# A change to a kernel

A Trainium2 kernel in raw Bass. Each change is traced through the code before it is run; then its result is given, and at the end why.

## The inputs

From the reference program:

~~~python
kernel_name = 'mk_gnn_preln_d2_gnn_r8_e4c010'
~~~

The reference program's inputs, by name, type and shape:

~~~text
x: float32 [2500, 256]
src: int32 [40000]
dst: int32 [40000]
edge_attr_128: float32 [40000, 128]
edge_attr_64: float32 [40000, 64]
L0_gnn_W1: float32 [256, 256]
L0_gnn_att_src1: float32 [4, 64]
L0_gnn_att_dst1: float32 [4, 64]
L0_gnn_b1: float32 [256]
L0_gnn_W2: float32 [256, 256]
L0_gnn_att_src2: float32 [1, 256]
L0_gnn_att_dst2: float32 [1, 256]
L0_gnn_b2: float32 [256]
L1_gnn_W_node: float32 [256, 128]
L1_gnn_b_node: float32 [128]
L1_gnn_W_edge: float32 [128, 128]
L1_gnn_b_edge: float32 [128]
L1_gnn_W_dist: float32 [64, 128]
L1_gnn_b_dist: float32 [128]
L1_gnn_W_comb: float32 [256, 256]
~~~

## The kernel

This version passes the check below. Parts that the changes do not touch are left out, as marked.

~~~python
from contextlib import ExitStack
import concourse.bass as bass
from concourse import mybir
FP32 = mybir.dt.float32
BF16 = mybir.dt.bfloat16
FP8 = mybir.dt.float8e4
U8 = mybir.dt.uint8
I32 = mybir.dt.int32
ALU = mybir.AluOpType
ACT = mybir.ActivationFunctionType
AX_X = mybir.AxisListType.X
P = 128
N, E = 2500, 40000
D = 256
HID = 128
DE, DC = 128, 64
NT = (N + P - 1) // P
NPAD = NT * P
NLAST = N - (NT - 1) * P
TE = 128
ET = (E + TE - 1) // TE
LAST_EDGES = E - (ET - 1) * TE
ER = P
EC = 320
EP = ER * EC
ETP = EP // TE
FULL_ROWS = E // EC
HALF = 64
HALVES = 2 * EC // HALF
KEYS = 4
KEY_ROWS = ETP // KEYS
FULL_KEY_ROWS = (ET - 1) // KEYS
PAD_NODE = NPAD - 1
PAIRS = (ET + 1) // 2
TILES = 2 * PAIRS
# ... lines 36 to 42 stand in the diff
RING = BATCHES * TURN
LANDING = 32
BEHIND = 24
# ... lines 46 to 51 left out
assert all(p * BY_RING[0] >> BY_RING[1] == p // RING and p * BY_MSG[0] >> BY_MSG[1] == p // MSG_RING
# ... lines 53 to 55 left out
GROUP = 4
PAIR = 2
PER_ITER = 2 * GROUP
assert PER_ITER == TURN
FIRST_PART = 160
ATTRS = 2 * 2 * GROUP * 128
NOW_A, NOW_B = 44, 46
NB = 25
NA = N // NB
HOT = NB + NA
# ... lines 66 to 78 left out
def bcast(ap, dims):
    return bass.AP(tensor=ap.tensor, offset=ap.offset, ap=[ap.ap[0], *dims])
# ... lines 81 to 90 left out
class Room:
    def __init__(self, flat):
        self.flat, self.at = flat, 0
        self.size = flat.ap[-1][1]
    def take(self, rows, shape, dt=FP32):
        n = 1
        for d in shape:
            n *= d
        words = -(-n * (1 if dt in (U8, FP8) else 2 if dt == BF16 else 4) // 4)
        assert self.at + words <= self.size, (self.at, words, self.size)
        ap = self.flat[0:rows, self.at:self.at + words]
        self.at += words
        if dt != FP32:
            ap = ap.bitcast(dt)[:, 0:n]
        if len(shape) > 1:
            names = [f"d{i}" for i in range(len(shape))]
            ap = ap.rearrange(f"p ({' '.join(names)}) -> p {' '.join(names)}", **dict(zip(names[1:], shape[1:])))
        return ap
class Kernel:
    def __init__(self, nc, ctx):
        self.nc, self.ctx = nc, ctx
        self.sems = []
    def sb(self, name, shape, dt=FP32, ctx=None):
# ... lines 114 to 116 left out
    def sem(self, name):
        self.sems.append(self.nc.alloc_semaphore(name=name))
        return self.sems[-1]
# ... lines 120 to 128 left out
    k.ident = k.sb("ident", [P, P])
# ... lines 130 to 132 left out
    k.hot = k.sb("hot", [P, EP], U8)
# ... lines 134 to 141 left out
    k.slot = k.sb("slot", [1, STEPS // LIST, LOAD], I32)
# ... lines 143 to 154 left out
    k.w_edge_comb = k.sb("w_edge_comb", [DE, D])
    k.w_comb1 = k.sb("w_comb1", [HID, D])
    k.w_dist = k.sb("w_dist_ext", [DC + 1, HID])
    k.bias3 = k.sb("bias3", [DC + 1, D], BF16)
    k.ones3 = k.sb("ones3", [DC + 1, P], BF16)
    k.ring = k.sb("ring", [P, 2 * RING * ROW])
    k.work = k.sb("work", [P, 3900])
    k.step_ex = k.sb("step_ex", [TE, ETP * 4])
    k.bank = [k.ps(f"bank{i}", [P, 512]) for i in range(8)]
class Rows:
    def __init__(self, k, name, width):
        self.width = width
        self.ring = k.ring[:, 0:2 * RING * width].rearrange("p (s c) -> p s c", c=width)
        self.pairs = k.ring[:, 0:2 * RING * width].rearrange("p (s c) -> p s c", c=2 * width)
        self.landing = [k.sem(f"{name}landing{n}") for n in range(LANDING)]
        self.landed = k.sem(name + "landed")
# ... lines 171 to 181 left out
def prepare_edges(k, block, room, src, dst):
# ... lines 183 to 212 left out
    rows = room.take(P, [NT, TE], I32)
# ... lines 214 to 299 left out
    def _(sp):
# ... lines 301 to 329 left out
        for width, at in ((8, k.spread[4]), (2, k.spread[1])):
            sp.dma_start(at.rearrange("(p j) c -> p (j c)", p=ER).rearrange("p (n j) -> p n j", j=EC),
                         bcast(zeros, [[0, width], [1, EC]])).then_inc(k.zero_out, 16)
        sp.dma_start(k.parts_dram[ET * P:TILES * P, 0:EC], zeros).then_inc(k.zero_out, 16)
        sp.dma_start(k.parts_dram[ET * P:TILES * P, EC:D + HID], zeros[:, 0:D + HID - EC]).then_inc(k.zero_out, 16)
# ... lines 335 to 379 left out
    def early_tables(dve):
# ... lines 381 to 385 left out
        dve.tensor_scalar(k.minus_key[:, :], k.hot_key[:, :], -1.0, None, ALU.mult).then_inc(k.key_ready, 1)
# ... lines 387 to 412 left out
    def _(dve):
# ... lines 414 to 433 left out
        dve.scalar_tensor_tensor(src_f[:, 1, :], src_q, -float(NB), src_i, ALU.mult, ALU.add).then_inc(ab_ready, 1)
# ... lines 435 to 450 left out
    def beside(dve, v):
# ... lines 452 to 465 left out
        elif v == 4:
            link(dve.tensor_reduce(rowflag[:, 1:2], k.stop[:, 1:1 + EC], AX_X, ALU.min))
            dve.tensor_copy(rowflag4, bcast(rowflag, [[1, 2], [0, 4]])).then_inc(flag_ready, 1)
# ... lines 469 to 505 left out
    def find_starts(dve, part):
# ... lines 507 to 512 left out
        elif part == 2:
# ... lines 514 to 517 left out
            dve.scalar_tensor_tensor(k.start_at[:, :], has, float(SKIP), start, ALU.mult, ALU.add).then_inc(k.start_ready, 1)
# ... lines 519 to 522 left out
def at_least(eng, sem, value):
    if not isinstance(value, int) or value > 0:
        eng.wait_ge(sem, value)
def rolled(eng, n, body, by=1):
    body(0)
    if by > 1:
        rounds = (n - 2) // by
        with eng.Fori(0, rounds) as r:
            for i in range(by):
                body(by * r + i + 1)
        for it in range(by * rounds + 1, n):
            body(it)
        return
    with eng.Fori(1, n - 1) as it:
        body(it)
    body(n - 1)
# ... lines 539 to 548 left out
    for it in range(ROLLED, TURNS):
        body(it, it % BATCHES)
def still(v, n):
    return not isinstance(v, int) or v < n
# ... lines 553 to 555 left out
def load_weights(k, block, room, x, w1, att_s1, att_d1, b1, w2, att_s2, att_d2, b2, w_node, b_node, w_edge, b_edge,
                 w_dist, b_dist, w_comb):
    H = att_s1.shape[0]
# ... lines 559 to 568 left out
    preset = k.sem("w_preset")
    w1_in = k.sem("w1_in")
    loaded = k.sem("w_loaded")
    turned = k.sem("w_turned")
    turned_out = k.sem("w_turned_out")
    folded = k.sem("w_folded")
    dve_chain = k.sem("w_chain")
    k.x_in = [k.sem(f"x_in{i}") for i in range(NT // GROUP)]
# ... lines 577 to 581 left out
    def _(act):
        act.wait_ge(preset, 1)
# ... lines 584 to 590 left out
        for n in range(NT // GROUP):
            first, whole = GROUP * n, min(GROUP, NT - 1 - GROUP * n)
            act.dma_start(k.x[:, first:first + whole, :],
                          x[first * P:(first + whole) * P, :].rearrange("(i p) c -> p i c", p=P)
                          ).then_inc(k.x_in[n], 16)
        act.dma_start(k.x[0:NLAST, NT - 1, :], x[(NT - 1) * P:N, :]).then_inc(k.x_in[NT // GROUP - 1], 16)
    def other_weights(act):
# ... lines 598 to 603 left out
        act.dma_start(k.bn[:, :], everywhere(b_node, HID)).then_inc(loaded, 16)
        act.dma_start(k.w_dist[DC:DC + 1, :], b_dist.rearrange("(a n) -> a n", a=1)).then_inc(loaded, 16)
# ... lines 606 to 608 left out
        act.dma_start(k.w_comb1[:, :], w_comb[0:HID, :]).then_inc(loaded, 16)
        act.dma_start(wc2, w_comb[HID:2 * HID, :]).then_inc(loaded, 16)
        act.dma_start(we, w_edge).then_inc(loaded, 16)
        act.dma_start(k.w_dist[0:DC, :], w_dist).then_inc(loaded, 16)
    @block.vector
    def _(dve):
        link = chain(dve, dve_chain)
        links.append(link)
        dve.memset(k.x[:, NT - 1, :], 0.0).then_inc(preset, 1)
# ... lines 618 to 632 left out
    def fold_tensor(pe):
        pe.wait_ge(loaded, 16 * 14)
        pe.transpose(pt, we, k.ident[:, :]).then_inc(turned, 1)
        pe.wait_ge(turned_out, 1)
        pe.matmul(pw, wet, wc2, start=True, stop=True)
        pe.matmul(pb[0:DC + 1, :], bcast(be, [[0, DC + 1]]), wc2, start=True, stop=True).then_inc(folded, 1)
    def fold_vector(dve):
# ... lines 640 to 645 left out
        dve.wait_ge(turned, 1)
        dve.tensor_copy(wet, pt).then_inc(turned_out, 1)
# ... lines 648 to 657 left out
def project_nodes(k, name, block, room, x_in, sums_in, w, heads, table_dram, bias, bias_set=None, x_ready=None,
# ... lines 659 to 661 left out
    table = k.nodes[:, :, 0:cols]
# ... lines 663 to 671 left out
    ps_t = [k.bank[i][:, 0:2 * P].rearrange("p (c n) -> p c n", n=P) for i in range(2)]
# ... lines 673 to 687 left out
    AT_ONCE = 4
    groups = NT // AT_ONCE
    links = []
    def prepare(dve, g):
        for v in range(AT_ONCE * g, AT_ONCE * (g + 1)):
            if x_ready and v % AT_ONCE == 0:
                dve.wait_ge(x_ready[g], 32 if g == groups - 1 else 16)
            if sums_in:
                dve.wait_ge(scaled, v + 1)
            dve.bn_stats(stats[:, v, :], x_in[:, v, :]).then_inc(stat_chain, 1)
# ... lines 698 to 729 left out
    def _(act):
# ... lines 731 to 734 left out
        def body(it):
            for t in range(AT_ONCE):
                v, s = AT_ONCE * it + t, t % 2
                if v + 1 < NT:
                    relu(v + 1, 1 - s)
                act.wait_ge(h_turned, v + 1)
                at_least(act, projected, v - 1)
                act.activation(ht[:, s, :, :], ps_t[s], ACT.Copy).then_inc(ht_ready, 1)
# ... lines 743 to 747 left out
        def body_sums(it):
            for t in range(AT_ONCE):
# ... lines 750 to 753 left out
                act.activation(ht[:, s, 1, :], ps_t[s][:, 1, :], ACT.Relu, bias=k.b1[:, 1:2]).then_inc(ht_ready, 1)
# ... lines 755 to 771 left out
    def _(pe):
        def turn(v, s):
            pe.wait_ge(h_ready, v + 1)
            at_least(pe, ht_ready, v - 1)
            for c in range(2):
                last = pe.transpose(ps_t[s][:, c, :], h[:, s, c * P:(c + 1) * P], k.ident[:, :])
            last.then_inc(h_turned, 1)
# ... lines 779 to 787 left out
        def body(it):
            if middle and it == 2:
                middle(pe)
            for t in range(AT_ONCE):
                v, s = AT_ONCE * it + t, t % 2
                if not isinstance(v, int) or v + 1 < NT:
                    turn(v + 1, 1 - s)
                project(v, s)
# ... lines 796 to 801 left out
    def _(dve):
# ... lines 803 to 808 left out
        def scale(v, s):
# ... lines 810 to 812 left out
            dve.tensor_tensor(h[:, s, :].rearrange("p (h c) -> p h c", h=sums_in), sums,
                              bcast(inv[:, tile, :].rearrange("p a c -> p (a c)"), [[1, sums_in], [0, D // sums_in]]),
                              ALU.mult).then_inc(h_ready, 1)
        if bias_set:
            dve.wait_ge(bias_set, 2)
        if not norm:
            link(dve.reciprocal(inv, x_in.rearrange("p i (h c) -> p i h c", h=sums_in)[:, :, :, D // sums_in]))
            scale(0, 0)
            scale(1, 1)
        def body(it):
            for t in range(AT_ONCE):
                v, s = AT_ONCE * it + t, t % 2
                if not norm and (not isinstance(v, int) or v + 2 < NT):
                    scale(v + 2, s)
                keep(v, s)
                if beside:
                    beside(dve, v)
        if norm:
# ... lines 831 to 833 left out
            for g in range(2, groups):
# ... lines 835 to 837 left out
            for g in range(groups):
                if 0 < g < groups - 1:
                    finish(dve, g + 1)
                body(g)
        else:
            rolled(dve, groups, body)
    return out_ready, alpha_out, stored, 16 * (NT // CH)
def edge_weights(k, name, H, block, room, alpha, table, step_ex, table_dram, rows, gathered, spread_out, attributes,
                 out_ready, alpha_out, stored, all_stored, compare_rest=None, fold=None):
    W = 2 * H
# ... lines 848 to 853 stand in the diff
    ex_rows = k.dram(name + "ex_rows", [ETP, H, TE])
    turns = room.take(P, [2, H * EC])
    sparse = turns.rearrange("p a n -> p (a n)").rearrange("p (j c) -> p j c", c=W)
# ... lines 857 to 859 left out
    parts = room.take(HOT, [3, H, NB], BF16)
# ... lines 861 to 868 left out
    if H == 1:
        start_row_i, start_row = room.take(P, [NT], I32), room.take(P, [NT])
        start_at_row, no_edges = room.take(P, [NT]), room.take(P, [NT])
        row_nodes = room.take(ER, [NT, P])
        ident_b = room.take(P, [P], BF16)
    hot = k.hot[:, :].bitcast(FP8)
    pick = [k.bank[4 + i][:, 0:G * H * NB].rearrange("p (g h b) -> p g h b", g=G, h=H) for i in range(PICKS)]
    F = turns[:, 0, :].rearrange("p (h j) -> p h j", h=H)
    max_rows = turns[:, 1, :].rearrange("p (j h) -> p j h", h=H)
# ... lines 878 to 880 left out
    as_t = free_x[:, (NT - 1) * D - ATTRS:(NT - 1) * D - ATTRS + H * EC].rearrange("p (h j) -> p h j", h=H)
    by_tile = H > 1
    ex_v = (turns.rearrange("p a n -> p (a n)")[0:KEY_ROWS, 0:KEYS * H * TE].rearrange("p (c h q) -> p c h q", c=KEYS, h=H)
            if by_tile else
            free_x[0:VP, H * EC:H * EC + VC * 2 * TE].rearrange("p (c n q) -> p c n q", c=VC, n=2))
    if H == 1:
        at = 1024
        node_rows = free_x[:, at:at + NT * P // 2].bitcast(BF16).rearrange("p (i r) -> p i r", i=NT)
# ... lines 889 to 895 stand in the diff
    ex_ps = ([k.bank[h][:, 0:ETP].rearrange("p (r c) -> p r c", c=KEYS) for h in range(H)] if by_tile else
             [k.bank[0][:, 0:STEPS * 2].rearrange("p (c v n) -> p c v n", c=VC, n=2)])
    def sem(n):
        return k.sem(name + n)
    tab_preset, tab_in, split, rows_read, summed = (sem("tab_preset"), sem("tab_in"), sem("split"), sem("rows_read"),
                                                    sem("summed"))
    first_in, sparse_in = sem("first_in"), sem("sparse_in")
    local_ready, turned, turned_used = sem("local_ready"), sem("turned"), sem("turned_used")
# ... lines 904 to 907 left out
    ex_out, ex_in, ex_turned, dve_chain = sem("ex_out"), sem("ex_in"), sem("ex_turned"), sem("chain")
    if H == 1:
        places_ready, rows_marked, rows_turned = sem("places_ready"), sem("rows_marked"), sem("rows_turned")
        rows_kept, node_picked, node_masked = sem("rows_kept"), sem("node_picked"), sem("node_masked")
    k.ex_used = sem("ex_used")
    def store_halves(eng, n):
        row, at = n // (HALVES // 2), n % (HALVES // 2) * HALF
        tiles = ex_rows.rearrange("(s c) h q -> c s h q", c=HALVES // 2)[n // 2]
        eng.dma_start(tiles[:, :, n % 2 * HALF:(n % 2 + 1) * HALF], ex[row:ER:2, :, at:at + HALF]).then_inc(ex_out, 16)
    @block.sync
    def _(sp):
        sp.wait_ge(alpha_out, 16)
        sp.wait_ge(tab_preset, 1)
        sp.dma_start(tab[NB:HOT, :, :], alpha_dram[0:N, :].rearrange("(a b) h -> a b h", b=NB)).then_inc(tab_in, 16)
        sp.wait_ge(spread_out, 16 * NT)
        sp.dma_start(sparse, spread.rearrange("(p j) c -> p j c", j=EC)).then_inc(sparse_in, 16)
# ... lines 924 to 929 stand in the diff
        if by_tile:
# ... lines 931 to 939 stand in the diff
            pool.iota(places.bitcast(I32), [[1, EC]], base=0, channel_multiplier=0).then_inc(places_ready, 1)
        pool.wait_ge(stored, all_stored)
        if compare_rest:
            pool.wait_ge(k.tile_src_ready, 1)
        for v in range(gathered):
# ... lines 945 to 950 left out
            rows.gather(k, pool, table_dram, v)
        if by_tile:
# ... lines 953 to 958 left out
        if not by_tile:
# ... lines 960 to 966 left out
    def _(act):
        if not by_tile:
            for n in range(NT // 4):
                act.wait_ge(rows_turned, n + 1)
                act.activation(row_nodes[:, 4 * n:4 * n + 4, :], ps_rows[n], ACT.Copy).then_inc(rows_kept, 1)
        act.wait_ge(score_ready, 1)
        act.activation(ex, score, ACT.Exp).then_inc(ex_ready, 1)
# ... lines 974 to 979 stand in the diff
    def _(pe):
        if not by_tile:
            pe.wait_ge(rows_marked, 1)
# ... lines 983 to 988 left out
        for g in range(groups):
# ... lines 990 to 995 left out
            at_least(pe, summed, g + 1 - PICKS)
            for j in range(G):
                columns = hot[0:HOT, (g * G + j) * P:(g * G + j + 1) * P]
                for n in range(3):
                    last = pe.matmul(pick[g % PICKS][:, j, :, :], columns, parts[:, n, :, :], start=n == 0, stop=n == 2)
            last.then_inc(rows_read, 1)
        pe.wait_ge(local_ready, 1)
        pe.matmul(small_r[0:H, 0:ER], local[:, 0, :], k.mirror[:, :], start=True, stop=True).then_inc(turned, 1)
        pe.wait_ge(turned_used, 1)
        pe.matmul(small_r[0:ER, 128:128 + H], across[:, 0, 0:ER], k.ident[0:H, 0:H], start=True,
                  stop=True).then_inc(turned, 1)
        pe.wait_ge(turned_used, 2)
        pe.matmul(small_r[0:ER, 256:256 + H], k.mirror[:, :], carry_r, start=True, stop=True).then_inc(turned, 1)
        pe.wait_ge(local_f_ready, 1)
        pe.matmul(small_f[0:H, 0:ER], local[:, 1, :], k.ident[:, :], start=True, stop=True).then_inc(turned_f, 1)
        pe.wait_ge(turned_f_used, 1)
        pe.matmul(small_f[0:ER, 128:128 + H], across[:, 1, 0:ER], k.ident[0:H, 0:H], start=True,
                  stop=True).then_inc(turned_f, 1)
        if fold:
            fold[0](pe)
# ... lines 1016 to 1024 stand in the diff
            for h in range(H):
# ... lines 1026 to 1036 stand in the diff
        link(dve.tensor_scalar(start_row_i, start_row_i, float(ROW_MUL), None, ALU.mult))
        link(dve.tensor_scalar(start_row_i, start_row_i, ROW_SHIFT, None, ALU.logical_shift_right))
        dve.tensor_scalar(no_edges, k.start_at[:, :], float(SKIP), NEG, ALU.is_ge, ALU.mult)
        dve.scalar_tensor_tensor(start_at_row, start_row_i, -float(EC), k.start_at[:, :], ALU.mult, ALU.add)
        link(dve.tensor_copy(start_row, start_row_i))
        dve.tensor_tensor(node_rows, bcast(k.iota_n[:, :], [[0, NT], [1, P]]), bcast(start_row, [[1, NT], [0, P]]),
                          ALU.is_equal).then_inc(rows_marked, 1)
        dve.wait_ge(places_ready, 1)
        link(dve.tensor_copy(places, places.bitcast(I32)))
# ... lines 1046 to 1052 stand in the diff
                dve.wait_ge(node_masked, i + 1)
                link(dve.tensor_reduce(node_max[:, i - 3:i + 1, 0], picked, AX_X, ALU.add))
        link(dve.tensor_tensor(node_max[:, :, 0], node_max[:, :, 0], no_edges, ALU.add))
    @block.vector
    def _(dve):
# ... lines 1058 to 1063 left out
        link(dve.tensor_scalar(away, k.ident[0:NB, 0:NB], -1.0, -NEG, ALU.add, ALU.mult))
        if compare_rest:
            compare_rest(dve)
        if not by_tile:
# ... lines 1068 to 1070 left out
        for n in range(3):
            once(dve.tensor_copy(parts[:, n, :, :], rest))
            if n < 2:
                once(dve.tensor_tensor(rest, rest, parts[:, n, :, :], ALU.subtract))
        dve.tensor_copy(parts[0:NB, 0, :, :], bcast(away, [[0, H], [1, NB]])).then_inc(split, 1)
        for g in range(groups):
            dve.wait_ge(rows_read, g + 1)
            dve.tensor_reduce(as_t[:, :, g * G:(g + 1) * G].rearrange("p h g -> p g h"), pick[g % PICKS], AX_X,
# ... lines 1079 to 1081 left out
        for c in range(W):
            last = dve.tensor_tensor_scan(full[:, c, :], k.same[:, 0:EC], sparse[:, :, c], first[:, c:c + 1],
                                          ALU.mult, ALU.add)
        link(last)
        dve.wait_ge(summed, groups)
# ... lines 1087 to 1090 left out
        dve.tensor_copy(local[:, 0, :], max_rows[:, 0, :]).then_inc(local_ready, 1)
# ... lines 1092 to 1095 left out
        dve.wait_ge(turned, 1)
# ... lines 1097 to 1099 left out
        dve.wait_ge(turned, 2)
        dve.tensor_copy(carry_r, small_r[0:ER, 128:128 + H]).then_inc(turned_used, 1)
        dve.wait_ge(turned, 3)
        link(dve.tensor_copy(carry[:, 0, :], small_r[0:ER, 256:256 + H]))
        for h in range(H):
            last = dve.scalar_tensor_tensor(max_rows[:, :, h], k.open[:, 1, :], carry[:, 0, h:h + 1],
                                            max_rows[:, :, h], ALU.add, ALU.max)
# ... lines 1107 to 1123 left out
        dve.scalar_tensor_tensor(F, F, SLOPE, F, ALU.mult, ALU.max)
        link(dve.scalar_tensor_tensor(score, score, SLOPE, score, ALU.mult, ALU.max))
        link(dve.tensor_tensor(score, score, F, ALU.subtract))
# ... lines 1127 to 1133 stand in the diff
        link(dve.tensor_tensor(node_max, node_max, alpha[:, :, 0:H], ALU.max))
        dve.tensor_tensor(self_e, alpha[:, :, 0:H], alpha[:, :, H:W], ALU.add)
        link(dve.tensor_tensor(node_max, node_max, alpha[:, :, H:W], ALU.add))
# ... lines 1137 to 1161 stand in the diff
        sp.dma_start(self.sb[0:LAST_EDGES, 0, 1, 0, 0:DC], k.ed[at, :]).then_inc(self.ready[0], 16)
    def load(self, k, sp, n, g):
        at = bass.ds((self.first_tile + GROUP * n) * TE, GROUP * TE)
        sp.dma_start(self.sb[:, g, 0, :, :], k.ea[at, :].rearrange("(t p) c -> p t c", p=TE)
# ... lines 1166 to 1200 stand in the diff
            at_least(sp, turned, GROUP * (n - 1))
            attributes.load(k, sp, n, g)
        def store(n, g):
            sp.wait_ge(parts_ready, PAIR * (n + 1))
# ... lines 1205 to 1214 stand in the diff
                for h in range(2):
# ... lines 1216 to 1222 stand in the diff
            sp.wait_ge(parts_ready, PER_ITER * iters + 1)
            sp.dma_start(k.parts_dram[(ET - 1) * P:ET * P, :], parts[:, 0, 0, :]).then_inc(parts_out[0], 16)
        sp.wait_ge(parts_out[0], 16 * (2 * iters + has_last))
        sp.wait_ge(parts_out[1], 16 * 2 * iters)
        if first_tile > 0:
# ... lines 1228 to 1252 stand in the diff
            if t == 2 * RING - SPARE:
                pool.wait_ge(k.ex_used, 1)
            if t >= 2 * RING and t % 2 == 0:
                pool.wait_ge(summed, t // 2 - RING + NT)
            rows.gather(k, pool, table_dram, t)
        for t in range(TILES - BEHIND, TILES):
# ... lines 1259 to 1288 stand in the diff
                else:
                    need = pe.value_load(k.need[0:1, bass.ds(it, 1), s:s + 1].rearrange("a i s -> a (i s)"), min_val=2,
                                         max_val=TILES)
                    pe.wait_ge(rows.landed, need)
                at_least(pe, added, v + 1 - SUMS)
                pair = rows.pair(slots[s])
                for n in range(2):
# ... lines 1296 to 1312 stand in the diff
            to = acc[:, at, :].rearrange("p a c -> p (a c)")
            dve.tensor_tensor(to, ps[b], to, ALU.add).then_inc(added, 1)
        def body(it, batch):
            before = step_list(dve, regs, k.node_tile_before, it, NT)
            for s in range(TURN):
                v, m = TURN * it + s, s % MSGS
# ... lines 1319 to 1324 stand in the diff
                    if still(v, PAIRS):
                        pair = rows.pair(TURN * batch + s).rearrange("p (x c) -> p x c", c=D // H + 1)
                        weights = step_ex.rearrange("p (v n) h -> p v (n h)", n=2)[:, step, :].rearrange("p a x -> p (a x)")
                        dve.wait_ge(rows.landed, 2 * v + 2)
                        dve.tensor_tensor(pair, pair, bcast(weights, [[1, 2 * H], [0, D // H + 1]]),
                                          ALU.mult).then_inc(msg_ready, 1)
                else:
                    weights = step_ex.rearrange("p (v n) -> p v n", n=2)[:, step, :].rearrange("p a n -> p (a n)")
                    for n in range(2):
                        last = dve.tensor_scalar(onehot[:, m, n, :], k.iota_n[0:TE, :], dst[:, n:n + 1],
                                                 weights[:, n:n + 1], ALU.is_equal, ALU.mult)
                    last.then_inc(onehot_ready, 1)
                if not isinstance(v, int) or v >= SUM_LAG:
                    add(v - SUM_LAG, (s - SUM_LAG) % SUMS, bass.ds(before[s], 1))
                if first_tile > 0 and s == TURN - 1 and (not isinstance(it, int) or 0 < it <= NT):
# ... lines 1340 to 1345 stand in the diff
            add(v, v % SUMS, bass.ds(before[v + SUM_LAG - STEPS], 1))
def attention_layer(k, name, H, x_in, sums_in, w, first_tile, tiles, gathered, inputs=None):
    width = D + H
    table = k.nodes[:, :, 0:width]
    alpha = k.nodes[:, :, width:width + 2 * H]
    table_dram = k.dram(name + "table_dram", [NPAD, width])
    spread_out = k.sem(name + "spread_out")
    early = Room(k.work[:, :])
    with k.nc.Block() as block:
        rows = Rows(k, name, width)
# ... lines 1356 to 1363 left out
        if inputs:
            edges_room = Room(k.ring[:, 0:(2 * RING - SPARE) * ROW])
            weights_room = Room(k.ring[:, (2 * RING - SPARE) * ROW:])
# ... lines 1367 to 1377 left out
            x_ready = k.x_in
        out_ready, alpha_out, stored, all_stored = project_nodes(k, name + "p_", block, early, x_in, sums_in, w, H,
                                                                 table_dram, ones_row, ones_set, x_ready, between,
                                                                 middle, beside, behind)
        @block.gpsimd
        def _(pool):
# ... lines 1384 to 1386 left out
            for i in range(NT):
                pool.wait_ge(out_ready, i + 1)
                pool.indirect_dma_start(k.spread[H], bass.IndirectOffsetOnAxis(ap=k.start_at[:, i:i + 1], axis=0),
# ... lines 1390 to 1400 stand in the diff
    with eng.Fori(0, (ROLLED - 1) // by) as r:
        for i in range(by):
            body(by * r + i + 1)
    for it in range(1 + (ROLLED - 1) // by * by, TURNS):
        body(it)
def edge_network(k, table_dram, out):
    acc = k.nodes[:, :, 0:D]
    HELD = TURN
# ... lines 1409 to 1411 left out
    THIRDS = MSG_RING // TURN
# ... lines 1413 to 1416 left out
    room = Room(k.ring[:, :])
    small = Room(k.work[:, :])
    with k.nc.Block() as block:
        def sem(name):
            return k.sem("e_" + name)
        node = room.take(TE, [HELD, 2, HID])
        parts = room.take(P, [HELD, 2, D + HID])
        msg = room.take(TE, [MSG_RING, 2 * D])
        gated = small.take(TE, [GATED, 2, HID])
        gated_t = small.take(HID, [2, 2, TE])
# ... lines 1427 to 1430 left out
        square = parts.rearrange("p s n c -> p (s n c)")[:, 0:NT * D].rearrange("p (i c) -> p i c", c=D)
        ps_t = [k.bank[i][:, 0:2 * TE].rearrange("p (n q) -> p n q", n=2) for i in range(2)]
# ... lines 1433 to 1437 left out
        turned = sem("turned")
        turned_out = sem("turned_out")
# ... lines 1440 to 1464 left out
            def body(it):
                for s in range(TURN):
                    v = TURN * it + s
                    if isinstance(v, int) and v < HELD:
                        continue
                    if still(v, PAIRS):
                        at_least(sp, z_ready, v + 1 - HELD)
                        load_part(sp, v, s)
# ... lines 1473 to 1500 left out
        def _(act):
            def copy_turned(v, s):
                act.wait_ge(turned, v + 1)
                at_least(act, combined, v - 1)
                act.activation(gated_t[:, s % 2, :, :], ps_t[s % 2], ACT.Copy).then_inc(turned_out, 1)
            def tanh(v, s, slot):
                act.wait_ge(z_ready, v + 1)
                at_least(act, summed, v - MSG_RING + NT)
                act.activation(msg[:, slot, :], z[:, s % 2, :], ACT.Tanh).then_inc(msg_ready, 1)
            def body(it, third):
                for s in range(TURN):
                    v = TURN * it + s
                    if still(v + 1, PAIRS):
                        copy_turned(v + 1, s + 1)
                    if (not isinstance(v, int) or v > 0) and still(v - 1, PAIRS):
                        tanh(v - 1, s + 1, (TURN * third + s - 1) % MSG_RING)
# ... lines 1517 to 1523 left out
            for g in range(FEWS):
                few = slice(FEW * g, FEW * (g + 1))
                act.wait_ge(added, final_after(g) + 1)
                act.activation(square[:, few, :], acc[:, few, :], ACT.Square).then_inc(square_ready, 1)
# ... lines 1528 to 1530 left out
        def _(pe):
            def turn(v, s):
                pe.wait_ge(gated_ready, v + 1)
                at_least(pe, turned_out, v - 1)
                for n in range(2):
                    last = pe.transpose(ps_t[s % 2][:, n, :], gated[:, s % GATED, n, :], k.ident[0:TE, 0:TE])
                last.then_inc(turned, 1)
            def combine(v, s):
                pe.wait_ge(turned_out, v + 1)
# ... lines 1540 to 1544 left out
            def scatter(v, s, slot):
                b = s % SUMS
                pe.wait_ge(msg_ready, v + 1 if still(v, PAIRS) else PAIRS)
# ... lines 1548 to 1558 left out
            def body(it):
                slots = step_list(pe, regs, k.msg_slot, it, MSG_RING)
                for s in range(TURN):
                    v = TURN * it + s
                    if still(v + 1, PAIRS):
                        turn(v + 1, s + 1)
                    if still(v, PAIRS):
                        combine(v, s)
                    if not isinstance(v, int) or v >= PLACE_LAG:
                        scatter(v - PLACE_LAG, (s - PLACE_LAG) % TURN, slots[s])
# ... lines 1569 to 1574 left out
        def _(dve):
            link = chain(dve, dve_chain)
            regs = [dve.alloc_register(f"e_tile{s}") for s in range(LIST)]
            def gate(v, s, it):
# ... lines 1579 to 1582 left out
                dve.tensor_tensor(gated[:, s % GATED, :, :], node[:, r, :, :], parts[0:TE, r, :, D:D + HID],
                                  ALU.mult).then_inc(gated_ready, 1)
# ... lines 1585 to 1590 left out
            def place(v, s):
                at_least(dve, summed, v + 1 - MSGS)
                dst = step_dst[:, bass.ds(v, 1), :].rearrange("p a n -> p (a n)")
                dve.tensor_tensor(onehot[:, s % MSGS, :, :], bcast(k.iota_n[0:TE, :], [[0, 2], [1, P]]),
                                  bcast(dst, [[1, 2], [0, P]]), ALU.is_equal).then_inc(onehot_ready, 1)
# ... lines 1596 to 1600 left out
            def body(it):
                before = step_list(dve, regs, k.node_tile_before, it, NT)
                for s in range(TURN):
                    v = TURN * it + s
                    if still(v + 2, PAIRS):
                        gate(v + 2, s + 2, it + (s + 2) // TURN)
                    if still(v, PAIRS):
                        add_part(v, s)
                    if still(v, PAIRS):
                        place(v, s)
                    if not isinstance(v, int) or v >= SUM_LAG:
                        add(v - SUM_LAG, (s - SUM_LAG) % TURN, bass.ds(before[s], 1))
                    for g in range(FEWS):
                        if isinstance(v, int) and v == final_after(g) + 4:
                            reduce(g)
                        if isinstance(v, int) and v == final_after(g) + 7:
                            finish(g)
# ... lines 1618 to 1655 left out
        k.ea, k.ed, k.x_dram = edge_attr_128, edge_attr_64, x
# ... lines 1657 to 1678 left out
~~~

## The check

Each version is built for the chip and then run in the instruction-level simulator with its race detector on. The run must end, and the outputs must be finite and agree with the reference within bounds. A version can fail by a data race, a semaphore race, a deadlock, NaN or inf, wrong values, a read of memory that it has not written, or a refusal by the build. The simulator fills memory that was never written with NaN and refuses most reads of bytes that still belong to an earlier tile. The race detector takes semaphore waits and drains, with what follows from them, as order. Queue order serves between TensorE's matmuls and transposes, except in the row-tile case below; on another engine it does not order a compute instruction's write after an earlier compute instruction's read, whatever the distance. It also counts as data races, when nothing orders them, two engines on one PSUM bank and 32-partition quadrant, reads included; two matmuls from different row tiles of one tiling mode into one bank and quadrant; and two Pool instructions in which different Q7 cores both read or both write the same 16 partitions, the cores being counted from each operand's start partition. A wait on an engine's compute instruction covers its earlier compute instructions. Most reads of SBUF or PSUM bytes last written under another tensor's name are refused, padding included.

## Change 1, to the kernel above

~~~diff
--- before.py
+++ after.py
@@ -36,7 +36,8 @@
 STEPS = PAIRS + NT - 1
 TURN = 8
 TURNS = STEPS // TURN
-ROLLED = 19
+ROLLED = 17
+AHEAD_A, AHEAD_B = 2, 1
 VC = 2
 VP = STEPS // VC
 BATCHES = 5
@@ -848,6 +849,7 @@
     G = 500 // (H * NB)
     groups = EC // G
     PICKS = 4
+    NODE_PICKS = 2
     alpha_dram = k.alpha_dram[H]
     spread = k.spread[H]
     max_rows_dram = k.dram(name + "max_rows", [EP, H])
@@ -889,7 +891,7 @@
         places = free_x[:, at + NT * P // 2:at + NT * P // 2 + EC]
         picked = free_x[:, (NT - 1) * D - 4 * EC:].rearrange("p (i j) -> p i j", j=EC)
         ps_rows = [k.bank[i][:, 0:4 * P].rearrange("p (i n) -> p i n", i=4) for i in range(5)]
-        ps_node = [k.bank[4 + i][:, 0:EC] for i in range(PICKS)]
+        ps_node = [k.bank[2 + i][:, 0:EC] for i in range(NODE_PICKS)]
     own, own_d = full[:, 0:H, :], full[:, H:W, :]
     score = ex = own
     small_r, small_f = k.bank[0], k.bank[1]
@@ -924,6 +926,12 @@
         if by_tile:
             sp.wait_ge(max_ready, 1)
             sp.dma_start(max_rows_dram.rearrange("(p j) h -> p j h", j=EC), max_rows).then_inc(max_out, 16)
+        def load_ahead():
+            sp.wait_ge(rows_read, groups)
+            for g in range(2):
+                attributes.load(k, sp, g, g)
+        if not by_tile:
+            load_ahead()
         sp.wait_ge(ex_ready, 1)
         for n in range(HALVES // 2):
             store_halves(sp, n)
@@ -931,9 +939,7 @@
             sp.wait_ge(max_out, 16)
             sp.wait_ge(ex_out, 16 * HALVES)
             sp.dma_start(ex_v, ex_rows.rearrange("(p c) h q -> p c h q", c=KEYS)).then_inc(ex_in, 16)
-        sp.wait_ge(rows_read, groups)
-        for g in range(2):
-            attributes.load(k, sp, g, g)
+            load_ahead()
     @block.gpsimd
     def _(pool):
         if not by_tile:
@@ -974,6 +980,7 @@
         act.wait_ge(ex_ready, 1)
         for n in range(HALVES // 2, HALVES):
             store_halves(act, n)
+        attributes.copy_ahead(act)
         act.wait_ge(self_ready, 1)
         act.activation(self_x, self_e, ACT.Exp).then_inc(self_done, 1)
     @block.tensor
@@ -1016,9 +1023,11 @@
         if not by_tile:
             pe.wait_ge(max_ready, 1)
             for i in range(NT):
-                at_least(pe, node_masked, i + 1 - PICKS)
-                pe.matmul(ps_node[i % PICKS], row_nodes[:, i, :], max_rows[:, :, 0], start=True, stop=True
+                at_least(pe, node_masked, i + 1 - NODE_PICKS)
+                pe.matmul(ps_node[i % NODE_PICKS], row_nodes[:, i, :], max_rows[:, :, 0], start=True, stop=True
                           ).then_inc(node_picked, 1)
+                if i % 2 and NT - i < 2 * TURN * attributes.ahead:
+                    attributes.work_ahead(k, pe, TURN * attributes.ahead - (NT - i) // 2 - 1)
         pe.wait_ge(turned_f_used, 2)
         pe.wait_ge(ex_in, 16 if by_tile else 16 * VC)
         if by_tile:
@@ -1026,11 +1035,21 @@
                 for c in range(KEYS):
                     last = pe.transpose(ex_ps[h][:, :, c], ex_v[:, c, h, :], k.ident[0:KEY_ROWS, 0:KEY_ROWS])
                 last.then_inc(ex_turned, 1)
+            for u in range(TURN * attributes.ahead):
+                attributes.work_ahead(k, pe, u)
         else:
             for c in range(VC):
                 for n in range(2):
                     last = pe.transpose(ex_ps[0][:, c, :, n], ex_v[:, c, n, :], k.ident[0:VP, 0:VP])
             last.then_inc(ex_turned, 1)
+    def keep_weights(dve):
+        for h in range(H):
+            dve.wait_ge(ex_turned, h + 1)
+            if by_tile:
+                last = dve.tensor_copy(step_ex[:, :, h], ex_ps[h].rearrange("p r c -> p (r c)"))
+            else:
+                last = dve.tensor_copy(step_ex, ex_ps[h].rearrange("p c v n -> p (c v n)"))
+        last.then_inc(k.ex_used, 1)
     def mark_rows(dve, link):
         link(dve.tensor_scalar(start_row_i, k.start_at[:, :], 6, None, ALU.logical_shift_right))
         dve.tensor_copy(ident_b, k.ident[:, :])
@@ -1046,7 +1065,7 @@
     def pick_nodes(dve, link):
         for i in range(NT):
             dve.wait_ge(node_picked, i + 1)
-            last = dve.scalar_tensor_tensor(picked[:, i % 4, :], places, start_at_row[:, i:i + 1], ps_node[i % PICKS],
+            last = dve.scalar_tensor_tensor(picked[:, i % 4, :], places, start_at_row[:, i:i + 1], ps_node[i % NODE_PICKS],
                                             ALU.is_equal, ALU.mult)
             last.then_inc(node_masked, 1)
             if i % 4 == 3:
@@ -1127,7 +1146,9 @@
         dve.sem_inc(score_ready, 1)
         if fold:
             fold[1](dve)
+        attributes.set_ones(dve)
         if by_tile:
+            keep_weights(dve)
             dve.wait_ge(max_in, 16 * NT)
         else:
             pick_nodes(dve, link)
@@ -1137,25 +1158,35 @@
         dve.scalar_tensor_tensor(node_max, node_max, SLOPE, node_max, ALU.mult, ALU.max)
         link(dve.scalar_tensor_tensor(self_e, self_e, SLOPE, self_e, ALU.mult, ALU.max))
         dve.tensor_tensor(self_e, self_e, node_max, ALU.subtract).then_inc(self_ready, 1)
+        if not by_tile:
+            keep_weights(dve)
         dve.wait_ge(self_done, 1)
         dve.wait_ge(stored, all_stored)
-        for h in range(H):
-            loop = table[:, :, h * (D // H + 1):(h + 1) * (D // H + 1)]
-            dve.tensor_tensor(loop, loop, bcast(self_x[:, :, h], [[H, NT], [0, D // H + 1]]), ALU.mult)
-        for h in range(H):
-            dve.wait_ge(ex_turned, h + 1)
-            if by_tile:
-                last = dve.tensor_copy(step_ex[:, :, h], ex_ps[h].rearrange("p r c -> p (r c)"))
-            else:
-                last = dve.tensor_copy(step_ex, ex_ps[h].rearrange("p c v n -> p (c v n)"))
-        last.then_inc(k.ex_used, 1)
+    def self_loop(dve, i):
+        loop = table[:, i, :].rearrange("p (h c) -> p h c", h=H)
+        dve.tensor_tensor(loop, loop, bcast(self_x[:, i, :], [[1, H], [0, D // H + 1]]), ALU.mult)
+    return self_loop
 class Attributes:
-    def __init__(self, k, name, first_tile):
-        self.first_tile = first_tile
-        room = (k.x[0:TE, 0:NT - 1, :].rearrange("p i c -> p (i c)")[:, (NT - 1) * D - ATTRS:] if first_tile == 0
-                else k.hot[0:TE, 0:4 * ATTRS].bitcast(FP32))
+    def __init__(self, k, name, first_tile, ahead):
+        self.first_tile, self.ahead = first_tile, ahead
+        bytes_of_x = (NT - 1) * D - ATTRS
+        if first_tile == 0:
+            room = k.x[0:TE, 0:NT - 1, :].rearrange("p i c -> p (i c)")[:, bytes_of_x:]
+            products = Room(k.work[:, :])
+        else:
+            room = k.hot[0:TE, 0:4 * ATTRS].bitcast(FP32)
+            products = Room(k.hot[:, 4 * ATTRS:8 * ATTRS].bitcast(FP32))
         self.sb = room.rearrange("p (g n t c) -> p g n t c", g=2, n=2, t=GROUP)
+        self.turned_sb = products.take(DE, [2, 2, P])
+        self.parts = products.take(P, [2, PAIR, D + HID])
+        self.used = products.at
+        self.ps_t = [k.bank[4 + i][:, 0:2 * P].rearrange("p (n c) -> p n c", c=P) for i in range(2)]
+        self.ps_p = [k.bank[6 + i][:, 0:D + HID] for i in range(2)]
         self.ready = [k.sem(f"{name}attrs_in{g}") for g in range(2)]
+        self.preset_zero, self.preset = k.sem(name + "preset_zero"), k.sem(name + "preset")
+        self.turned, self.turned_out = k.sem(name + "turned"), k.sem(name + "turned_out")
+        self.parts_made, self.parts_ready = k.sem(name + "parts_made"), k.sem(name + "parts_ready")
+        self.parts_out = [k.sem(f"{name}parts_out{g}") for g in range(2)]
     def load_last(self, k, sp):
         at = bass.ds((ET - 1) * TE, LAST_EDGES)
         sp.dma_start(self.sb[0:LAST_EDGES, 0, 0, 0, :], k.ea[at, :]).then_inc(self.ready[0], 16)
@@ -1166,35 +1197,77 @@
                      ).then_inc(self.ready[g], 16)
         sp.dma_start(self.sb[:, g, 1, :, 0:DC], k.ed[at, :].rearrange("(t p) c -> p t c", p=TE)
                      ).then_inc(self.ready[g], 16)
-def sum_messages(k, name, H, block, room, table_dram, acc, step_ex, rows, gathered, attributes, first_tile, tiles):
+    def set_ones(self, dve):
+        for n in range(2):
+            dve.memset(self.sb[:, n, 1, :, DC:], 0.0).then_inc(self.preset_zero, 1)
+        dve.wait_ge(self.preset_zero, 2)
+        dve.memset(self.sb[:, 0, 1, :, DC:DC + 1], 1.0).then_inc(self.preset, 1)
+        dve.memset(self.sb[:, 1, 1, :, DC:DC + 1], 1.0).then_inc(self.preset, 1)
+    def turn(self, k, pe, u, j, it):
+        if isinstance(u, int) and u == 0:
+            pe.wait_ge(self.preset, 2)
+        pe.wait_ge(self.ready[j // GROUP], 32 * it + 32)
+        at_least(pe, self.turned_out, u - 1)
+        for n in range(2):
+            last = pe.transpose(self.ps_t[j % 2][:, n, 0:TE], self.sb[:, j // GROUP, n, j % GROUP, :],
+                                k.ident[0:TE, 0:TE])
+        last.then_inc(self.turned, 1)
+    def products(self, k, pe, u, j):
+        pe.wait_ge(self.turned_out, u + 1)
+        at_least(pe, self.parts_ready, u - 1)
+        ea_t, ed_t = self.turned_sb[:, j % 2, 0, :], self.turned_sb[0:DC + 1, j % 2, 1, :]
+        pe.matmul(self.ps_p[j % 2][:, 0:D], k.ones3[:, :], k.bias3[:, :], start=True, stop=False)
+        pe.matmul(self.ps_p[j % 2][:, 0:D], ea_t, k.w_edge_comb[:, :], start=False, stop=True)
+        pe.matmul(self.ps_p[j % 2][:, D:D + HID], ed_t, k.w_dist[:, :], start=True, stop=True
+                  ).then_inc(self.parts_made, 1)
+    def work_ahead(self, k, pe, u):
+        if u == 0:
+            self.turn(k, pe, 0, 0, 0)
+        if u + 1 < TURN * self.ahead:
+            self.turn(k, pe, u + 1, (u + 1) % TURN, (u + 1) // TURN)
+        self.products(k, pe, u, u % TURN)
+    def copy_turned(self, act, u, j):
+        act.wait_ge(self.turned, u + 1)
+        at_least(act, self.parts_made, u - 1)
+        act.activation(self.turned_sb[:, j % 2, :, 0:TE], self.ps_t[j % 2][:, :, 0:TE], ACT.Copy).then_inc(self.turned_out, 1)
+    def copy_parts(self, act, u, j, it):
+        act.wait_ge(self.parts_made, u + 1)
+        slot = j // PAIR % 2
+        if j % PAIR == 0:
+            at_least(act, self.parts_out[slot], 16 * (2 * it + j // GROUP))
+        act.activation(self.parts[:, slot, j % PAIR, :], self.ps_p[j % 2], ACT.Copy).then_inc(self.parts_ready, 1)
+    def copy_turn(self, act, it):
+        for j in range(PER_ITER):
+            self.copy_turned(act, PER_ITER * it + j, j)
+            self.copy_parts(act, PER_ITER * it + j, j, it)
+    def copy_ahead(self, act):
+        n = TURN * self.ahead
+        self.copy_turned(act, 0, 0)
+        for u in range(n):
+            if u + 1 < n:
+                self.copy_turned(act, u + 1, (u + 1) % TURN)
+            self.copy_parts(act, u, u % TURN, u // TURN)
+def sum_messages(k, name, H, block, room, table_dram, acc, step_ex, rows, gathered, attributes, first_tile, tiles,
+                 self_loop):
     cols = D + H
     SUMS = 4
     iters = tiles // PER_ITER
     has_last = tiles % PER_ITER
-    assert has_last in (0, 1) and ROLLED <= iters and iters + has_last < TURNS
+    ahead = attributes.ahead
+    assert has_last in (0, 1) and ROLLED + ahead <= iters and iters + has_last < TURNS
     def sem(n):
         return k.sem(name + n)
     MSGS = 4
     onehot = room.take(TE, [MSGS, 2, P])
     step_dst = k.step_dst[:, :].rearrange("p (v n) -> p v n", n=2)
     ps = [k.bank[i][:, 0:cols] for i in range(SUMS)]
-    attrs = attributes.sb
-    attrs_t = room.take(DE, [2, 2, P])
-    parts = room.take(P, [2, PAIR, D + HID])
-    ps_t = [k.bank[4 + i][:, 0:2 * P].rearrange("p (n c) -> p n c", c=P) for i in range(2)]
-    ps_p = [k.bank[6 + i][:, 0:D + HID] for i in range(2)]
+    parts, parts_ready, parts_out, turned = (attributes.parts, attributes.parts_ready, attributes.parts_out,
+                                             attributes.turned)
     onehot_ready = sem("onehot_ready")
     msg_ready = sem("msg_ready")
     summed = sem("summed_step")
     added = sem("added")
-    preset = sem("preset")
-    preset_zero = sem("preset_zero")
     x_in = sem("x_in")
-    turned = sem("turned")
-    turned_out = sem("turned_out")
-    parts_made = sem("parts_made")
-    parts_ready = sem("parts_ready")
-    parts_out = [sem(f"parts_out{g}") for g in range(2)]
     @block.sync
     def _(sp):
         def load(n, g):
@@ -1205,10 +1278,6 @@
             at = bass.ds((first_tile + PAIR * n) * P, PAIR * P)
             sp.dma_start(k.parts_dram[at, :].rearrange("(t p) c -> p t c", p=P),
                          parts[:, g, :, :]).then_inc(parts_out[g], 16)
-        if first_tile > 0:
-            sp.wait_ge(k.ex_used, 1)
-            sp.dma_start(k.x[:, 0:NT - 1, :], k.x_dram[0:(NT - 1) * P, :].rearrange("(i p) c -> p i c", p=P)
-                         ).then_inc(x_in, 16)
         def body(it):
             for g in range(2):
                 n = 2 * it + g
@@ -1216,7 +1285,14 @@
                     store(2 * n + h, h)
                 if not isinstance(n, int) or n + 2 < 2 * iters:
                     load(n + 2, g)
-        rolled(sp, iters, body)
+        body(0)
+        if first_tile > 0:
+            sp.wait_ge(k.ex_used, 1)
+            sp.dma_start(k.x[:, 0:NT - 1, :], k.x_dram[0:(NT - 1) * P, :].rearrange("(i p) c -> p i c", p=P)
+                         ).then_inc(x_in, 16)
+        with sp.Fori(1, iters - 1) as it:
+            body(it)
+        body(iters - 1)
         if has_last:
             sp.wait_ge(turned, GROUP * (2 * iters - 1))
             attributes.load_last(k, sp)
@@ -1228,25 +1304,12 @@
             sp.wait_ge(x_in, 16)
     @block.scalar
     def _(act):
-        act.wait_ge(k.ex_used, 1)
-        def copy_turned(u, j):
-            act.wait_ge(turned, u + 1)
-            at_least(act, parts_made, u - 1)
-            act.activation(attrs_t[:, j % 2, :, 0:TE], ps_t[j % 2][:, :, 0:TE], ACT.Copy).then_inc(turned_out, 1)
-        def copy_parts(u, j, it):
-            act.wait_ge(parts_made, u + 1)
-            slot = j // PAIR % 2
-            if j % PAIR == 0:
-                at_least(act, parts_out[slot], 16 * (2 * it + j // GROUP))
-            act.activation(parts[:, slot, j % PAIR, :], ps_p[j % 2], ACT.Copy).then_inc(parts_ready, 1)
-        def body(it):
-            for j in range(PER_ITER):
-                copy_turned(PER_ITER * it + j, j)
-                copy_parts(PER_ITER * it + j, j, it)
-        rolled(act, iters, body)
+        with act.Fori(ahead, iters - 1) as it:
+            attributes.copy_turn(act, it)
+        attributes.copy_turn(act, iters - 1)
         if has_last:
-            copy_turned(PER_ITER * iters, 0)
-            copy_parts(PER_ITER * iters, 0, iters)
+            attributes.copy_turned(act, PER_ITER * iters, 0)
+            attributes.copy_parts(act, PER_ITER * iters, 0, iters)
     @block.gpsimd
     def _(pool):
         for t in range(gathered, TILES):
@@ -1259,30 +1322,15 @@
             rows.report(pool, t)
     @block.tensor
     def _(pe):
-        pe.wait_ge(preset, 2)
         pe.wait_ge(k.ex_used, 1)
-        def turn(u, j, it):
-            pe.wait_ge(attributes.ready[j // GROUP], 32 * it + 32)
-            at_least(pe, turned_out, u - 1)
-            for n in range(2):
-                last = pe.transpose(ps_t[j % 2][:, n, 0:TE], attrs[:, j // GROUP, n, j % GROUP, :],
-                                    k.ident[0:TE, 0:TE])
-            last.then_inc(turned, 1)
-        def products(u, j):
-            pe.wait_ge(turned_out, u + 1)
-            at_least(pe, parts_ready, u - 1)
-            ea_t, ed_t = attrs_t[:, j % 2, 0, :], attrs_t[0:DC + 1, j % 2, 1, :]
-            pe.matmul(ps_p[j % 2][:, 0:D], k.ones3[:, :], k.bias3[:, :], start=True, stop=False)
-            pe.matmul(ps_p[j % 2][:, 0:D], ea_t, k.w_edge_comb[:, :], start=False, stop=True)
-            pe.matmul(ps_p[j % 2][:, D:D + HID], ed_t, k.w_dist[:, :], start=True, stop=True
-                      ).then_inc(parts_made, 1)
         slot_regs = [pe.alloc_register(f"{name}slot{s}") for s in range(LIST)]
         def body(it, batch):
             slots = step_list(pe, slot_regs, k.slot, it, RING)
             for s in range(TURN):
                 v, b = TURN * it + s, s % SUMS
-                if still(v, tiles):
-                    turn(v, s, it)
+                u = v + TURN * ahead
+                if still(u, tiles):
+                    attributes.turn(k, pe, u, s, it + ahead)
                 pe.wait_ge(onehot_ready, v + 1)
                 if H > 1:
                     pe.wait_ge(msg_ready, v + 1 if still(v, PAIRS) else PAIRS)
@@ -1296,17 +1344,12 @@
                     last = pe.matmul(ps[b], onehot[:, s % MSGS, n, :], pair[:, n * cols:(n + 1) * cols],
                                      start=n == 0, stop=n == 1)
                 last.then_inc(summed, 1)
-                if still(v, tiles):
-                    products(v, s)
+                if still(u, tiles):
+                    attributes.products(k, pe, u, s)
         rolled_ring(pe, body)
     @block.vector
     def _(dve):
         regs = [dve.alloc_register(f"{name}tile{s}") for s in range(LIST)]
-        for n in range(2):
-            dve.memset(attrs[:, n, 1, :, DC:], 0.0).then_inc(preset_zero, 1)
-        dve.wait_ge(preset_zero, 2)
-        dve.memset(attrs[:, 0, 1, :, DC:DC + 1], 1.0).then_inc(preset, 1)
-        dve.memset(attrs[:, 1, 1, :, DC:DC + 1], 1.0).then_inc(preset, 1)
         def add(v, b, at):
             dve.wait_ge(summed, v + 1)
             at_least(dve, added, v)
@@ -1319,6 +1362,9 @@
                 step = bass.ds(v, 1)
                 dst = step_dst[:, step, :].rearrange("p a n -> p (a n)")
                 at_least(dve, summed, v + 1 - MSGS)
+                if isinstance(v, int) and v < TURN:
+                    for i in range(s * NT // TURN, (s + 1) * NT // TURN):
+                        self_loop(dve, i)
                 if H > 1:
                     dve.tensor_tensor(onehot[:, m, :, :], bcast(k.iota_n[0:TE, :], [[0, 2], [1, P]]),
                                       bcast(dst, [[1, 2], [0, P]]), ALU.is_equal).then_inc(onehot_ready, 1)
@@ -1340,6 +1386,7 @@
                     dve.wait_ge(x_in, 16)
                     x_tile = k.x[:, bass.ds(it - 1, 1), :].rearrange("p a c -> p (a c)")
                     dve.tensor_tensor(x_tile, x_tile, k.b2[:, :], ALU.add)
+        dve.wait_ge(k.ex_used, 1)
         rolled_ring(dve, body)
         before = step_list(dve, regs[0:SUM_LAG], k.node_tile_before, STEPS // LIST, NT)
         for v in range(STEPS - SUM_LAG, STEPS):
@@ -1390,11 +1437,12 @@
                                         alpha[:, i, :], None, bounds_check=EP - 1,
                                         oob_is_err=False).then_inc(spread_out, 16)
         step_ex = k.step_ex[:, :].rearrange("p (t h) -> p t h", h=H) if H > 1 else k.step_ex[:, 0:STEPS * 2]
-        attributes = Attributes(k, name, first_tile)
-        edge_weights(k, name + "w_", H, block, Room(k.work[:, :]), alpha, table, step_ex, table_dram, rows, gathered,
+        attributes = Attributes(k, name + "t_", first_tile, AHEAD_A if first_tile == 0 else AHEAD_B)
+        self_loop = edge_weights(k, name + "w_", H, block, Room(k.work[:, :]), alpha, table, step_ex, table_dram, rows, gathered,
                      spread_out, attributes, out_ready, alpha_out, stored, all_stored, compare_rest, fold)
-        sum_messages(k, name + "s_", H, block, Room(k.work[:, :]), table_dram, table, step_ex, rows, gathered,
-                     attributes, first_tile, tiles)
+        onehots = Room(k.work[:, 2048:])
+        sum_messages(k, name + "s_", H, block, onehots, table_dram, table, step_ex, rows, gathered, attributes,
+                     first_tile, tiles, self_loop)
     k.free_sems()
 def rolled_turns(eng, body, by=1):
     body(0)
~~~

### Trace

1. Diff, in order.
 - Constants: `ROLLED` 19 to 17, new `AHEAD_A, AHEAD_B = 2, 1`, `NODE_PICKS = 2`; `ps_node` moves from banks 4-7 to banks 2-3.
 - Sync: the attribute loads become `load_ahead`, placed earlier for H == 1.
 - Scalar: `copy_ahead` before the self exp.
 - Tensor: `work_ahead` inside the node-pick loop (H == 1) or after the ex transposes (H > 1).
 - Vector: `set_ones` and `keep_weights` move; `self_loop` is deferred into the first turn of `sum_messages`.
 - `Attributes` owns `turned_sb`, `parts`, banks 4-7 and the moved semaphores.
 - `sum_messages`: sync x load after `body(0)`, scalar loop from `ahead`, its `ex_used` wait dropped, tensor tiles shifted by `ahead`, `onehot` at `k.work[:, 2048:]`.

2. Counts. E = 40000 gives ET = 313, PAIRS = 157, STEPS = 176, TURNS = 22. `FIRST_PART = 160` suggests tiles 160 and 153: iters 20 and 19, has_last 0 and 1. The assert asks 17+2 <= 20 and 17+1 <= 19, and both hold. In rolled trips u reaches at most 135+16 = 151 < 160 and 135+8 = 143 < 153, so a dynamic `still(u, tiles)` is truthful. The body of `rolled_ring` is left out. In `rolled_turns` with by = 1, trips 1-16 run in the loop and range(17, 22) follows, with no gap.

3. Space. `turned_sb` is 2*2*128 = 512 words and `parts` 2*2*384 = 1536, together 2048. In layer 2 they occupy hot bytes 8192-16384, a room of exactly 2048 words; in layer 1 work words 0-2048. `onehot` is 1024 words at 2048-3072 of 3900.

4. Layer 1 (four heads): does Scalar overwrite live work bytes, now that `act.wait_ge(k.ex_used, 1)` is gone? `turns` is 2*1280 = 2560 words from 0; `ex_v` is 4*4*128 = 2048 words from 0. `copy_turned` waits `turned >= 1`, an increment on a PE transpose issued after all transposes of `ex_v`; a wait on it covers those. `max_rows` went out under `sp.wait_ge(max_out, 16)` before the `ex_v` load. F is last read by the linked `score - F`, before `score_ready`. That room is free by then.

5. Do the early products read folded weights before they exist? `w_edge_comb` and `bias3` come from `fold[1](dve)`. `set_ones` follows it on Vector, and `turn` for u == 0 has `pe.wait_ge(self.preset, 2)`. That wait covers the fold. `w_dist` loads are covered by `pe.wait_ge(loaded, 16 * 14)` in `fold_tensor`, earlier on PE.

6. Does `set_ones` collide with `as_t` in layer 1 (x words 2816-4096)? Its readers precede the `link`ed score ops, so Vector has waited on them. The loads write columns 0:DC and all of n = 0, disjoint from DC: on n = 1. In layer 1 the loads still follow `ex_ready`; in layer 2 they target hot and wait `rows_read >= groups`, which covers every PE read of `hot`.

7. PSUM in layer 2. `ps_node` on banks 2-3 meets `ps_rows[2]` and `[3]`, which Scalar copies. The nearby `rows_kept` wait lines are left out. The matmul reads `row_nodes` for all tiles, and pick on bank 4 already needs the fifth copy finished. Banks 4-7: PE reaches `work_ahead` after `local_ready`, which follows Vector's `dve.wait_ge(summed, groups)`, hence its reads of pick. `ps_node` reuse waits `node_masked >= i - 1`, right for two banks. Banks 0-3 for the sums: PE waits `ex_used`, after `keep_weights` and the masks. In layer 1 the ex transposes use banks 0-3, the ahead work 4-7: disjoint.

8. `work_ahead` indices for H == 1: odd i with NT-i < 16. i = 5 gives u = 8-7-1 = 0; i = 7 gives 1; i = 19 gives 7. All eight occur once. For H > 1, u runs 0-15.

9. Deadlock in the ahead phase? PE at u issues turn(u+1), then products(u), which needs `turned_out >= u+1`. Scalar issues copy_turned(0), copy_turned(1), copy_parts(0), copy_turned(2). copy_turned(u+1) needs `parts_made >= u`, given by products(u-1). products(u) needs `parts_ready >= u-1`, from copy_parts(u-2), before copy_turned(u) on Scalar. copy_parts(4) needs `parts_out[0] >= 16`: Sync's `body(0)` stores after `parts_ready >= 2`, and no x load stands in front of it now. Load 2 needs `turned >= 4`, load 3 `turned >= 8`; in layer 1 loads 4 and 5 need 12 and 16, all within 16. `ready` for it = 1 is 64, reached by loads 2 and 3. The cycle does not close.

10. Layer 2 Sync then waits `ex_used`, from Vector's `keep_weights`, after the node picks and ex transposes. Vector wants `x_in` only from it = 1. No cycle. For the last tile, u = 152 at it = 18 waits 32*20 = 640 = 19*32 + 32 from `load_last`, itself behind `turned >= 148`.

11. Deferred `self_loop`: it has no increment, yet `add` reads and writes the same table tile on Vector. Is this an unordered same-engine write and read? `add(v)` waits `summed >= v+1`; PE's step v waited `onehot_ready >= v+1`, incremented after `self_loop` of turn slot v. So tiles below (v+1)*20//8 are covered: 2, 5, 7, and so on. Step v's node tile is at most v. The chain orders it. `still`-free int v in `body(0)` makes all 20 tiles run once: bounds 0,2,5,7,10,12,15,17,20.

12. `self_x` now stays live while `onehot` is written. In layer 2, `turns` is 640 words and words 2048-3072 probably fall in `row_nodes` (2560 words, read already). In layer 1 the words past 2560 hold tables whose takes are left out, so the position of `self_x` cannot be fixed. A clash would need it within 2560-3072. Nothing printed puts it there.

13. `step_ex`: Vector's own copy is read after `dve.wait_ge(k.ex_used, 1)`. `self_done` and `stored` are waited before the sums. The pool's ring wait on `ex_used` still follows the fold. The broadcast `[[1, H], [0, D // H + 1]]` matches `(h c)` with h = H.

14. Weighing: no fault follows from the printed lines. The riskiest new access is `self_loop`'s unsignalled write before `add`, closed by `dve.wait_ge(summed, v + 1)` through `onehot_ready`. The residual doubt is the unseen place of `self_x` and the body of `rolled_ring`. The forecast is a pass.

Verdict before the run: it passes the check (chance of passing: 77 in 100).

### Result

The version passed the check. It also gave the right result on a Trainium2 chip.

## Why change 1 passed

A near version failed with a data race:

~~~text
RaceCondition: Single-core race (core 0)
READ(step_ex) without proper synchronization with prior op WRITE(step_ex) which is DVE instruction #966, but this READ is only synchronized with DVE instructions through #965.
Prior Instruction I-10326 : DVE TensorCopy wait:S[bw_ex_turned]>=1 out=[dt.float32@step_ex_set:[[1280, 128], [1, 352]]] in=[dt.float32@bank0_set:[[512, 128], [1, 352]]]  update:S[bw_ex_used]++1
[cut]
~~~

From that version to this one:

~~~diff
--- before.py
+++ after.py
@@ -1387,4 +1387,5 @@
                     x_tile = k.x[:, bass.ds(it - 1, 1), :].rearrange("p a c -> p (a c)")
                     dve.tensor_tensor(x_tile, x_tile, k.b2[:, :], ALU.add)
+        dve.wait_ge(k.ex_used, 1)
         rolled_ring(dve, body)
         before = step_list(dve, regs[0:SUM_LAG], k.node_tile_before, STEPS // LIST, NT)
~~~

The place most easily broken is layer 2's read of `step_ex`. There `keep_weights` ends with `last = dve.tensor_copy(step_ex, ...)` and increments `k.ex_used`. It runs after the increment of `self_ready`, so `dve.wait_ge(self_done, 1)` covers only what precedes that copy. In `sum_messages` step v = 0 gets no wait from `at_least(dve, summed, v + 1 - MSGS)`, since its value is -3. The self loops follow, and then `dve.tensor_scalar(onehot[:, m, n, :], ..., weights[:, n:n + 1], ...)` reads `step_ex`.

Earlier the copy came before the memsets, and `dve.wait_ge(preset_zero, 2)` covered it. The change moves that wait into `set_ones`, ahead of the copy. The added `dve.wait_ge(k.ex_used, 1)` replaces it.

The near version lacks only that line. Its message names the writer as the `bw_ex_turned` TensorCopy with a 352-wide output, which is 2 * `STEPS`, updating `bw_ex_used`. The reader is synchronised only through the instruction before that writer, which is likely the one that increments `self_ready`. The part of the message shown does not print the reader; with one head the `tensor_scalar` is the only read of `step_ex` in the printed code.

The rule is the checker's: only waits and drains order a read after a write on this engine. The Trainium skill's VectorE page agrees that the pipeline flush after each operation does not make a same-engine read-after-write safe, though it also measured that one intervening operation removes the stale read on the chip. With four heads, linked operations come after the copy.

The trace in hindsight. Step 13 decided it: it closes the read of `step_ex` with `dve.wait_ge(k.ex_used, 1)`. It does not say that the moved `dve.wait_ge(preset_zero, 2)` had given this order before. Step 14 ranks the `self_loop` write as riskiest, while the run shows that the `step_ex` read breaks once its line is missing.



Step 2 took the tile counts from `FIRST_PART`. Step 5 rests on the unprinted end of the fold, step 7 on unprinted lines around `rows_kept`, step 11 on the unprinted node lists, and step 12 on a guess about where `self_x` lies. The pass settles, for the simulator, that these and `rolled_ring` cause no fault; the chip run also gave the right result.

To carry over. When a block holding a wait is moved ahead of a write on the same VectorE queue, check which later read relied on that wait, and look for a new wait between that write and the read.
